# A change to a kernel

A Trainium2 kernel in raw Bass. Each change is traced through the code before it is run; then its result is given, and at the end why.

## The inputs

The reference program's inputs, by name, type and shape:

~~~text
x: float32 [4, 512, 256]
ctx_1024: float32 [4, 64, 256]
L0_attn_q_weight: float32 [256, 16, 16]
L0_attn_v_weight: float32 [256, 16, 16]
L0_attn_out_w: float32 [256, 256]
L0_attn_out_b: float32 [256]
L0_xattn_Wq: float32 [256, 1024]
L0_xattn_bq: float32 [1024]
L0_xattn_Wk: float32 [256, 1024]
L0_xattn_bk: float32 [1024]
L0_xattn_Wv: float32 [256, 1024]
L0_xattn_bv: float32 [1024]
L0_xattn_Wo: float32 [1024, 256]
L0_xattn_bo: float32 [256]
L0_ffn_Ws: float32 [256, 8]
L0_ffn_bs: float32 [8]
L0_ffn_W1: float32 [8, 256, 1024]
L0_ffn_b1: float32 [8, 1024]
L0_ffn_W2: float32 [8, 1024, 256]
L0_ffn_b2: float32 [8, 256]
~~~

## The kernel

This version passes the check below. Parts that the changes do not touch are left out, as marked.

~~~python
def build_program(nc, A, out):
    import concourse.bass as bass
    from concourse import mybir
    from concourse.alu_op_type import AluOpType as ALU
    from contextlib import ExitStack
    import numpy as np
    F32, F32R, BF16 = mybir.dt.float32, mybir.dt.float32r, mybir.dt.bfloat16
    I32, U32 = mybir.dt.int32, mybir.dt.uint32
    ACT = mybir.ActivationFunctionType
    AX = mybir.AxisListType
    P = 128
    T, B, D = A["x"].shape
    ROWS = T * B
    NT = ROWS // P
    NJ = B // P
    MC = D // P
    HS = A["L0_attn_q_weight"].shape[1]
    HD = D // HS
    CB, CK, _ = A["ctx_1024"].shape
    HX = 16
    DK = A["L0_xattn_Wq"].shape[1] // HX
    HK = HX * CK
    NC = HX * DK // P
    E = A["L0_ffn_Ws"].shape[1]
    CAP = ROWS // E
    F = A["L0_ffn_W1"].shape[2]
    FC = F // P
    NH = CAP // P
    PAIRS = [(0, 1), (1, 2), (2, 3), (0, 2), (1, 3), (0, 3)]
    NP = len(PAIRS)
    NBITS = 30
    SEARCHES = NBITS // 2
    EPS = 1e-5
    NV = 5
# ... lines 35 to 37 left out
    xn3_dram = nc.dram_tensor("xn3_rows", (ROWS, D), F32, kind="Internal").ap()
# ... lines 39 to 78 left out
    ctx = ExitStack()
    with ctx:
        sem = lambda name: ctx.enter_context(nc.semaphore(name))
        def region(tensors, stack=None):
            got = [(stack or ctx).enter_context(nc.sbuf_tensor(n, s, d)) for n, s, d in tensors]
            return got if len(got) > 1 else got[0]
        def overlay(*sets):
# ... lines 86 to 89 left out
            for k in order[:-1]:
                with ExitStack() as turn:
                    got[k] = [turn.enter_context(nc.sbuf_tensor(n, s, d)) for n, s, d in sets[k]]
            got[order[-1]] = [ctx.enter_context(nc.sbuf_tensor(n, s, d)) for n, s, d in sets[order[-1]]]
            return [got[k] for k in range(len(sets))]
        ident, mask16 = region([("ident", [P, P], F32), ("mask16", [P, P], F32)])
# ... lines 96 to 99 left out
        bias_cols, b1_cols = region([("bias_cols", [P, 3 * NC], F32), ("b1_cols", [P, E * FC], F32)])
# ... lines 101 to 112 left out
        (X,), (onehot, iota_rep, xg) = overlay(
            [("X", [P, NT, D], F32)],
            [("onehot", [P, 2, P, NT], BF16), ("iota_rep", [P, P, NT], BF16), ("xg", [P, 2, NH, D], F32)])
# ... lines 116 to 122 left out
        (H_hi, H_lo), attn, (W2_hi, W2_lo), (_, W2_raw) = overlay(
            [("H_hi", [P, CB, NC, D], F32R), ("H_lo", [P, CB, NC, D], F32R)],
            [("xn1", [P, T, D], F32), ("xnT", [P, MC, T, P], F32), ("q", [P, 2, T, D], F32),
             ("dif0", [P, NP, D], F32), ("sq", [P, NP, D], F32), ("acc", [P, T, D], F32),
             ("wqa", [P, MC, D], F32), ("wva", [P, MC, D], F32),
             ("owa", [P, MC, D], F32), ("owT", [P, MC, D], F32), ("Nw", [P, MC, D], F32),
             ("MTs", [P, MC, P], F32), ("dist", [P, NP, HS], F32), ("ex", [P, NP, HS], F32),
             ("den", [P, T, HS], F32), ("rden", [P, T, HS], F32),
             ("Wk", [P, MC, HK], F32), ("ctx_sb", [P, 2, D], F32), ("bias_raw", [3 * NC, P], F32),
             ("b1_raw", [E * FC, P], F32),
             ("outb_bc", [P, D], F32), ("Wq", [P, MC, HK], F32)],
            [("W2_hi", [P, 4, FC, D], F32R), ("W2_lo", [P, 4, FC, D], F32R)],
            [("beside2", [P, 4, FC, D], F32), ("W2_raw", [P, 4, FC, D], F32)])
        (xn1, xnT, q, dif0, sq, acc, wqa, wva, owa, owT, Nw, MTs, dist, ex, den, rden, Wk, ctx_sb,
         bias_raw, b1_raw, outb_bc, Wq) = attn
        dif = [dif0[:], Wq[:].rearrange("p a n -> p (a n)")[:, 0:NP * D].rearrange("p (a n) -> p a n", a=NP)]
        (WqT, mixT, _, ctxT, Wv, Wo), late, ffn = overlay(
# ... lines 140 to 153 left out
        prob, xn2, xT_hi, xT_lo, xn3, PT_hi, PT_lo = late
        (xgT_hi, xgT_lo, hbuf, ybuf, keys, thr, trial, base, reached, flags, step_i, cnt, gt, eq,
         rank_gt, rank_eq, ones_f, offs, vals, vals_h, posm, second, list_sb, rest, b2_bc, logits, rowmax) = ffn
        banks = [ctx.enter_context(nc.psum_tensor(f"bank{i}", [P, 512], F32)) for i in range(8)]
        ld_x = [sem(f"ld_x{j}") for j in range(NJ)]
        ld = {n: sem(f"ld_{n}") for n in ("cols", "ctx", "wqa", "attw", "outb", "small", "wq", "wk", "wv")}
        xn3_stored = sem("xn3_stored")
        x2_stored = sem("x2_stored")
        ident_ready, consts_ready, ones_ready = sem("ident_ready"), sem("consts_ready"), sem("ones_ready")
        pool_order, dve_order = sem("pool_order"), sem("dve_order")
        full = [sem(f"full{b}") for b in range(8)]
        cols_ready, ctxT_ready, owT_ready, MT_ready, Nw_ready = (
            sem(n) for n in ("cols_ready", "ctxT_ready", "owT_ready", "MT_ready", "Nw_ready"))
        WqT_ready, bq_placed, kv_ready = (
            sem(n) for n in ("WqT_ready", "bq_placed", "kv_ready"))
        G_hi_ready, G_ready = (sem(n) for n in ("G_hi_ready", "G_ready"))
        V_zeroed, V_ready = (sem(n) for n in ("V_zeroed", "V_ready"))
        H_hi_ready, H_ready = sem("H_hi_ready"), sem("H_ready")
        var1_ready, rstd1_ready, xn1_ready, xnT_ready, q_ready = (
            sem(n) for n in ("var1_ready", "rstd1_ready", "xn1_ready", "xnT_ready", "q_ready"))
        dif_ready, sq_ready, dist_ready, ex_ready, weighted, summed, scaled, mixed, mixT_ready = (
            sem(n) for n in ("dif_ready", "sq_ready", "dist_ready", "ex_ready", "weighted", "summed", "scaled",
                             "mixed", "mixT_ready"))
        xb_ready, x1_ready, var2_ready, rstd2_ready = (
            sem(n) for n in ("xb_ready", "x1_ready", "var2_ready", "rstd2_ready"))
        turns = [("cols", 7, cols_ready, 2), ("ctxT", 4, ctxT_ready, 1)]
        turns += [(f"T0{m}", m, xnT_ready, m + 1) for m in range(MC)]
        turns += [(f"q0{m}", 2 + m, q_ready, m + 1) for m in range(2)]
        turns += [("owT", 5, owT_ready, 1), ("MT", 6, MT_ready, 1), ("WqT0", 7, WqT_ready, 1), ("N", 5, Nw_ready, 1),
                  ("WqT1", 6, WqT_ready, 2), ("WqT2", 7, WqT_ready, 3), ("WqT3", 5, WqT_ready, 4)]
        def chunk_turns(c):
            K_next = [(f"KT{c + 1}", 4, kv_ready, 2 * c + 4)] if c + 1 < NC else []
            return (K_next + [(f"G{c}{m}", 5 + (MC * c + m) % 3, G_ready, MC * c + m + 1) for m in range(MC)]
                    + [(f"VT{c}", 4, V_ready, 2 * c + 2)])
        CHUNKS_AT = {0: (0,), 1: (1,), 2: (2,), 3: (3, 4), 4: (5, 6, 7)}
        def block_turns(what, j):
            bank, by = {"T": (0, xnT_ready), "M": (0, mixT_ready), "q": (2, q_ready), "y": (2, x1_ready)}[what]
            return [(f"{what}{j}{m}", bank + m, by, 2 * j + m + 1) for m in range(2)]
        turns += [("KT0", 4, kv_ready, 2)]
        for s in range(NJ + 1):
            if s + 1 < NJ:
                turns += block_turns("T", s + 1) + block_turns("q", s + 1)
            turns += chunk_turns(CHUNKS_AT[s][0])
            if s >= 1:
                turns += block_turns("M", s - 1) + block_turns("y", s - 1)
            for c in CHUNKS_AT[s][1:]:
                turns += chunk_turns(c)
        part1 = len(turns)
        for c in range(NC):
            turns += [(f"H{c}{m}", (5, 7)[m], H_ready, 2 * c + m + 1) for m in range(2)]
# ... lines 204 to 206 left out
        for what, b, by, count in turns:
# ... lines 208 to 212 left out
        def bank_free(what):
            b, _, before = where[what]
            if before:
                nc.tensor.wait_ge(*before)
            return banks[b]
        def bank_full(eng, what):
            b, n, _ = where[what]
            eng.wait_ge(full[b], n + 1)
            return banks[b]
        def filled(mm, what):
            mm.then_inc(full[where[what][0]], 1)
        block = ctx.enter_context(nc.Block())
        v3 = lambda ap, a: ap.rearrange("p (a n) -> p a n", a=a)
# ... lines 226 to 230 left out
        def sp_part1(sp):
            def load_x(j):
                sp.dma_start(X[:, j::NJ, :], x_rows[:, j::NJ, :]).then_inc(ld_x[j], 16)
            load_x(0)
            sp.dma_start(wqa[:], wq_s).then_inc(ld["wqa"], 16)
            load_x(1)
            sp.dma_start(ctx_sb[:], ctx_rows).then_inc(ld["ctx"], 16)
            sp.dma_start(owa[:], ow_s).then_inc(ld["attw"], 16)
            sp.dma_start(wva[:], wv_s).then_inc(ld["attw"], 16)
            sp.dma_start(Wq[:], chunked(A["L0_xattn_Wq"])).then_inc(ld["wq"], 16)
            sp.dma_start(Wk[:], chunked(A["L0_xattn_Wk"])).then_inc(ld["wk"], 16)
            load_x(2)
            load_x(3)
            sp.dma_start(Wv[:], chunked(A["L0_xattn_Wv"])).then_inc(ld["wv"], 16)
            sp.dma_start(Wo[:], chunked(A["L0_xattn_Wo"])).then_inc(xn3_stored, 16)
        def pool_constants(pool, order):
# ... lines 247 to 253 left out
        def pool_tables(pool, order):
            g = nc.gpsimd
            order(g.memset(mask16[:], 1.0 / HD ** 0.5))
            m16 = mask16[:].rearrange("p (a n) -> p a n", n=HD)
            order(g.affine_select(out=m16, in_=m16, compare_op=ALU.is_ge, fill=0.0, base=0,
                                  pattern=[[-HD, P // HD], [0, HD]], channel_multiplier=1))
            order(g.affine_select(out=m16, in_=m16, compare_op=ALU.is_ge, fill=0.0, base=HD - 1,
                                  pattern=[[HD, P // HD], [0, HD]], channel_multiplier=-1))
            order(g.memset(blk_ones[:], 1.0))
            b16 = blk_ones[:].rearrange("p (a n) -> p a n", n=NT)
            order(g.affine_select(out=b16, in_=b16, compare_op=ALU.is_ge, fill=0.0, base=0,
# ... lines 265 to 280 left out
        def pool_part1(pool, order):
            g = nc.gpsimd
            def inverse_std(tiles, var_ready, n, done):
                pool.wait_ge(var_ready, n)
                order(g.tensor_scalar(rstd[:, tiles], mv[:, tiles, 1], EPS, None, ALU.add))
                k = len(range(*tiles.indices(NT)))
                order(g.tensor_tensor(rstd[:, tiles], rstd[:, tiles], neg_half[:, 0:k], ALU.pow))
                order(g.tensor_tensor(nmean[:, tiles], mv[:, tiles, 0], rstd[:, tiles], ALU.mult))
                g.tensor_scalar(nmean[:, tiles], nmean[:, tiles], -1.0, None, ALU.mult).then_inc(done, 1)
            inverse_std(slice(0, NT, NJ), var1_ready, 1, rstd1_ready)
            pool_tables(pool, order)
            inverse_std(slice(1, NT, NJ), var1_ready, 2, rstd1_ready)
            pool.wait_ge(ld["outb"], 16)
            for s in range(NJ):
                if s >= 1:
                    pool.wait_ge(scaled, s)
                    g.tensor_tensor(acc[:], acc[:], q[:, (s - 1) % 2], ALU.add).then_inc(mixed, 1)
                if s + 2 < NJ:
                    inverse_std(slice(s + 2, NT, NJ), var1_ready, s + 3, rstd1_ready)
                pool.wait_ge(xn1_ready, T * (s + 1))
                g.tensor_tensor(X[:, s::NJ, :], X[:, s::NJ, :],
                                outb_bc[:].unsqueeze(1).to_broadcast([P, T, D]), ALU.add).then_inc(xb_ready, 1)
# ... lines 303 to 309 left out
            inverse_std(slice(NJ - 2, NT, NJ), var2_ready, NJ - 1, rstd2_ready)
            inverse_std(slice(NJ - 1, NT, NJ), var2_ready, NJ, rstd2_ready)
        def pair_sums(eng, w, order):
            order(eng.tensor_tensor(acc[:, 0:2, :], w[:, 0:2, :], w[:, 3:5, :], ALU.add))
            order(eng.tensor_tensor(acc[:, 2:4, :], w[:, 1:3, :], w[:, 3:5, :], ALU.add))
            order(eng.tensor_tensor(acc[:, 1:3, :], acc[:, 1:3, :], w[:, 0:3:2, :], ALU.subtract))
            return eng.tensor_tensor(acc[:, 0:4:3, :], acc[:, 0:4:3, :], w[:, 5:6, :].to_broadcast([P, 2, D]), ALU.add)
        def act_part1(act):
            a = nc.scalar
            def normalise(j):
# ... lines 320 to 326 left out
            def xnT_evac(j):
                for m in range(MC):
                    ps = bank_full(act, f"T{j}{m}")
                    a.activation(xnT[:, m], v3(ps[:], T), ACT.Copy).then_inc(xnT_ready, 1)
            def q_evac(j, *halves):
                if j >= 2:
                    act.wait_ge(mixed, j - 1)
                for m in halves or range(2):
                    ps = bank_full(act, f"q{j}{m}")
                    a.activation(q[:, j % 2, 2 * m:2 * m + 2], v3(ps[:], 2), ACT.Copy).then_inc(q_ready, 1)
            def squares(j):
                act.wait_ge(dif_ready, j + 1)
                if j >= 1:
                    act.wait_ge(dist_ready, j)
                a.activation(sq[:], dif[j % 2], ACT.Square).then_inc(sq_ready, 1)
            def weights_of(j):
                act.wait_ge(dist_ready, j + 1)
                if j >= 1:
                    act.wait_ge(weighted, j)
                a.activation(ex[:], dist[:], ACT.Exp, scale=-1.0 / HD ** 0.5).then_inc(ex_ready, 1)
            def K_evac(c):
                ps = bank_full(act, f"KT{c}")
                if c == 0:
# ... lines 350 to 357 left out
            def K_ahead(c):
                if c + 1 < NC:
                    K_evac(c + 1)
            def V_evac(c):
                ps = bank_full(act, f"VT{c}")
                for h in range(2):
                    s = slice(h * DK, (h + 1) * DK)
                    a.activation(V_bd[s, c, :, h, :], v3(ps[s, 0:CB * CK], CB), ACT.Identity,
                                 bias=bias_cols[s, 2 * NC + c:2 * NC + c + 1]).then_inc(V_ready, 1)
            def G_evac(c):
                for m in range(MC):
                    ps = bank_full(act, f"G{c}{m}")
                    a.activation(G_hi[:, :, m, c * P:(c + 1) * P], v3(ps[:], CB), ACT.Copy,
                                 scale=DK ** -0.5).then_inc(G_hi_ready, 1)
                V_evac(c)
            act.wait_ge(ident_ready, 1)
            a.activation(warm[:], ident[:, 0:1], ACT.Exp)
            for k, name in enumerate(("L0_xattn_bq", "L0_xattn_bk", "L0_xattn_bv")):
# ... lines 376 to 380 left out
            act.dma_start(bs_bc[:], row_broadcast(A["L0_ffn_bs"], E)).then_inc(ld["small"], 16)
            act.dma_start(ws_sb[:], chunked(A["L0_ffn_Ws"])).then_inc(ld["small"], 16)
            act.wait_ge(ld_x[0], 16)
            xnT_evac(0)
            ps = bank_full(act, "ctxT")
            a.activation(ctxT[:], v3(ps[:], MC), ACT.Copy).then_inc(ctxT_ready, 1)
            normalise(1)
            q_evac(0)
            ps = bank_full(act, "owT")
            a.activation(owT[:], v3(ps[:], MC), ACT.Copy).then_inc(owT_ready, 1)
            xnT_evac(1)
            ps = bank_full(act, "cols")
            a.activation(bias_cols[:], ps[:, 0:3 * NC], ACT.Copy).then_inc(cols_ready, 1)
            a.activation(b1_cols[:], ps[:, 32:32 + E * FC], ACT.Copy).then_inc(cols_ready, 1)
            ps = bank_full(act, "N")
            a.activation(Nw[:], v3(ps[:], MC), ACT.Copy).then_inc(Nw_ready, 1)
            squares(0)
            weights_of(0)
            K_evac(0)
            for s in range(NJ + 1):
                if 1 <= s and s + 1 < NJ:
                    xnT_evac(s + 1)
                if 1 <= s < NJ:
                    squares(s)
                if s + 1 < NJ:
                    q_evac(s + 1, 0)
                if 1 <= s < NJ:
                    weights_of(s)
                if s + 1 < NJ:
                    q_evac(s + 1, 1)
                K_ahead(CHUNKS_AT[s][0])
                G_evac(CHUNKS_AT[s][0])
                if s >= 1:
                    for m in range(MC):
                        ps = bank_full(act, f"M{s - 1}{m}")
                        a.activation(mixT[:, m], v3(ps[:], T), ACT.Copy).then_inc(mixT_ready, 1)
                if s + 2 < NJ:
                    normalise(s + 2)
                for c in CHUNKS_AT[s][1:]:
                    K_ahead(c)
                    G_evac(c)
        def dve_part1(dve, order):
            v = nc.vector
            def statistics(j, var_ready):
                for t in range(T):
                    ins = v.bn_stats(stats[:, t * NJ + j, :], X[:, t * NJ + j, :])
                order(ins)
                for t in range(T):
                    ins = v.bn_aggr(mv[:, t * NJ + j, :], stats[:, t * NJ + j, :])
                ins.then_inc(var_ready, 1)
            def low_parts(c):
                for m in range(MC):
                    ps = bank_full(dve, f"G{c}{m}")
                    dve.wait_ge(G_hi_ready, MC * c + m + 1)
                    s = slice(c * P, (c + 1) * P)
                    v.scalar_tensor_tensor(out=G_lo[:, :, m, s], in0=v3(ps[:], CB), scalar=DK ** -0.5,
                                           in1=raw(G_hi[:, :, m, s]), op0=ALU.mult, op1=ALU.subtract).then_inc(G_ready, 1)
            def WqT_evac(k):
                ps = v3(bank_full(dve, f"WqT{k}")[:], 2)
                for c in range(2):
                    ins = v.tensor_scalar(WqT[:, 2 * k + c, 0:D - 1], ps[:, c, 0:D - 1], ps[:, c, D - 1:D], None,
                                          ALU.subtract)
                ins.then_inc(WqT_ready, 1)
            def add_residual(j):
                dve.wait_ge(xb_ready, j + 1)
                for m in range(2):
                    ps = bank_full(dve, f"y{j}{m}")
                    rows = X[:, 2 * m * NJ + j:(2 * m + 1) * NJ + j + 1:NJ, :]
                    v.tensor_tensor(rows, v3(ps[:], 2), rows, ALU.add).then_inc(x1_ready, 1)
            def statistics2(j):
                dve.wait_ge(x1_ready, 2 * (j + 1))
                statistics(j, var2_ready)
            def scale(j):
                dve.wait_ge(summed, j + 1)
                v.tensor_tensor(by_head(acc[:]), by_head(acc[:]),
                                rden[:].rearrange("p a h -> p (a h)").unsqueeze(2).to_broadcast([P, T * HS, HD]),
                                ALU.mult).then_inc(scaled, 1)
            by_head = lambda ap: ap.rearrange("p a (h d) -> p (a h) d", d=HD)
            for j in range(2):
                dve.wait_ge(ld_x[j], 16)
                statistics(j, var1_ready)
            dve.wait_ge(consts_ready, 1)
            v.tensor_copy(trials_i[:], trials_f[:]).then_inc(ones_ready, 1)
            ps = bank_full(dve, "MT")
            v.tensor_tensor(MTs[:], v3(ps[:, 0:MC * P], MC), mask16[:].unsqueeze(1).to_broadcast([P, MC, P]),
                            ALU.mult).then_inc(MT_ready, 1)
            for s in range(NJ + 1):
                if s < NJ:
                    Q, w = q[:, s % 2], dif[s % 2]
                    dve.wait_ge(q_ready, 2 * (s + 1))
                    if s == 1:
                        dve.wait_ge(WqT_ready, NC // 2)
                    v.tensor_tensor(w[:, 0:3], Q[:, 1:4], Q[:, 0:3], ALU.subtract)
                    v.tensor_tensor(w[:, 3:5], Q[:, 2:4], Q[:, 0:2], ALU.subtract)
                    v.tensor_tensor(w[:, 5:6], Q[:, 3:4], Q[:, 0:1], ALU.subtract).then_inc(dif_ready, 1)
                if s == 0:
                    dve.wait_ge(cols_ready, 1)
                    v.tensor_copy(WqT[:, :, D - 1], bias_cols[:, 0:NC]).then_inc(bq_placed, 1)
                    for k in range(NC // 2):
                        WqT_evac(k)
                if 2 <= s < NJ:
                    add_residual(s - 2)
                if 1 <= s < NJ:
                    scale(s - 1)
                if 2 <= s < NJ:
                    statistics2(s - 2)
                if s < NJ:
                    if s + 2 < NJ:
                        dve.wait_ge(ld_x[s + 2], 16)
                        statistics(s + 2, var1_ready)
                    dve.wait_ge(sq_ready, s + 1)
                    if s >= 1:
                        dve.wait_ge(ex_ready, s)
                    v.tensor_reduce(dist[:].rearrange("p a h -> p (a h)"),
                                    sq[:].rearrange("p a (h d) -> p (a h) d", d=HD), AX.X, ALU.add).then_inc(dist_ready, 1)
                    dve.wait_ge(ex_ready, s + 1)
                    v.tensor_tensor(den[:, 0:2], ex[:, 0:2], ex[:, 3:5], ALU.add)
                    order(v.tensor_tensor(den[:, 2:4], ex[:, 1:3], ex[:, 3:5], ALU.add))
                    order(v.tensor_tensor(den[:, 1:3], den[:, 1:3], ex[:, 0:3:2], ALU.add))
                    order(v.tensor_tensor(den[:, 0:4:3], den[:, 0:4:3], ex[:, 5:6].to_broadcast([P, 2, HS]), ALU.add))
                    order(v.tensor_scalar(den[:], den[:], 1.0, None, ALU.add))
                    order(v.reciprocal(rden[:], den[:]))
                    order(v.tensor_scalar(rden[:, 2:4], rden[:, 2:4], -1.0, None, ALU.mult))
                    v.tensor_tensor(by_head(w), by_head(w),
                                    ex[:].rearrange("p a h -> p (a h)").unsqueeze(2).to_broadcast([P, NP * HS, HD]),
                                    ALU.mult).then_inc(weighted, 1)
                low_parts(CHUNKS_AT[s][0])
                if s == NJ - 1:
                    dve.wait_ge(weighted, NJ)
                    dve.wait_ge(full[1], where[f"M{NJ - 2}1"][1] + 1)
                    pair_sums(v, dif[s % 2], order).then_inc(summed, 1)
                    scale(s)
                    dve.wait_ge(scaled, NJ)
                    v.tensor_tensor(acc[:], acc[:], q[:, s % 2], ALU.add).then_inc(mixed, 1)
                if s >= NJ - 1:
                    add_residual(s - 1)
                    statistics2(s - 1)
                for c in CHUNKS_AT[s][1:]:
                    low_parts(c)
        def pe_part1(pe):
            t = nc.tensor
            def xn_transpose(j):
                pe.wait_ge(xn1_ready, T * (j + 1))
                for m in range(MC):
                    ps = bank_free(f"T{j}{m}")
                    for r in range(T):
                        mm = t.transpose(ps[:, r * P:(r + 1) * P], xn1[:, r, m * P:(m + 1) * P], ident[:])
                    filled(mm, f"T{j}{m}")
# ... lines 529 to 553 left out
            def WqT_transpose(k):
                ps = bank_free(f"WqT{k}")
                for c in (2 * k, 2 * k + 1):
                    for m in range(MC):
                        o = (c % 2) * D + m * P
                        mm = t.transpose(ps[:, o:o + P], Wq[:, m, c * P:(c + 1) * P], ident[:])
                filled(mm, f"WqT{k}")
# ... lines 561 to 565 left out
            def K_ahead(c):
                if c + 1 < NC:
                    K_product(c + 1)
            def V_product(c):
                if c == 0:
                    pe.wait_ge(ld["wv"], 16)
                ps = bank_free(f"VT{c}")
                for m in range(MC):
                    mm = t.matmul(ps[:, 0:CB * CK], Wv[:, m, c * P:(c + 1) * P], ctxT[:, m], start=m == 0, stop=m == MC - 1)
                filled(mm, f"VT{c}")
            def G_product(c):
                pe.wait_ge(kv_ready, 2 * (c + 1))
                kT = kv_bd[:, c % 2].rearrange("p b h k -> p (b h k)")
                for m in range(MC):
                    ps = bank_free(f"G{c}{m}")
                    filled(t.matmul(ps[:], WqT[:, c, m * P:(m + 1) * P], kT, start=True, stop=True), f"G{c}{m}")
                V_product(c)
            pe.wait_ge(ident_ready, 1)
            xn_transpose(0)
            pe.wait_ge(ld["ctx"], 16)
            ps = bank_free("ctxT")
            for m in range(MC):
                for k in range(2):
                    o = m * CB * CK + k * P
                    mm = t.transpose(ps[:, o:o + P], ctx_sb[:, k, m * P:(m + 1) * P], ident[:])
            filled(mm, "ctxT")
            pe.wait_ge(ld["wqa"], 16)
            q_product(0)
            pe.wait_ge(ld["attw"], 32)
            ps = bank_free("owT")
            for m in range(MC):
                for k in range(MC):
                    mm = t.transpose(ps[:, m * D + k * P:m * D + (k + 1) * P], owa[:, k, m * P:(m + 1) * P], ident[:])
            filled(mm, "owT")
            ps = bank_free("MT")
            for m in range(MC):
                for k in range(MC):
                    s = slice(m * P, (m + 1) * P)
                    mm = t.matmul(ps[:, s], wva[:, k, s], wqa[:, k, s], start=k == 0, stop=k == MC - 1)
            filled(mm, "MT")
            xn_transpose(1)
            pe.wait_ge(ld["cols"], 64)
            ps = bank_free("cols")
            t.transpose(ps[:, 0:3 * NC], bias_raw[:], ident[0:3 * NC, 0:3 * NC])
            filled(t.transpose(ps[:, 32:32 + E * FC], b1_raw[:], ident[0:E * FC, 0:E * FC]), "cols")
            pe.wait_ge(ld["wq"], 16)
            WqT_transpose(0)
            pe.wait_ge(MT_ready, 1)
            pe.wait_ge(owT_ready, 1)
            ps = bank_free("N")
            for m in range(MC):
                mm = t.matmul(ps[:, m * D:(m + 1) * D], MTs[:, m], owT[:, m], start=True, stop=True)
            filled(mm, "N")
            for k in range(1, NC // 2):
                WqT_transpose(k)
            pe.wait_ge(ld["wk"], 16)
            pe.wait_ge(ctxT_ready, 1)
            K_product(0)
            pe.wait_ge(WqT_ready, NC // 2)
            pe.wait_ge(bq_placed, 1)
            pe.wait_ge(Nw_ready, 1)
            for s in range(NJ + 1):
                if 1 <= s and s + 1 < NJ:
                    xn_transpose(s + 1)
                if s + 1 < NJ:
                    q_product(s + 1)
                K_ahead(CHUNKS_AT[s][0])
                G_product(CHUNKS_AT[s][0])
                if s >= 1:
                    mix_transpose(s - 1)
                    y_product(s - 1)
                for c in CHUNKS_AT[s][1:]:
                    K_ahead(c)
                    G_product(c)
        LEAD_T, LEAD, LAG = 3, 2, 1
        steps = lambda a, b: [At(0, k, NJ) for k in range(a, b)]
        DONE = LAG + 1
        STEPS = steps(-LEAD_T, NT + DONE)
        H_STEPS = STEPS[:LEAD_T + 1]
        H_BEFORE, H_BEFORE_ACT, H_BEFORE_EXP = ((0, 1), (2, 3), (4, 5), (6, 7)), ((0, 1), (2, 3), (5,), (7,)), {-2: 4, -1: 6}
        def run_steps(step, H_chunk=None, H_before=H_BEFORE):
# ... lines 647 to 815 left out
        PLACES = 4
# ... lines 817 to 825 left out
        def half(nth):
            e, j = nth // 4, nth % 4
            W = slice(j, j + 1) if j < 2 else slice((j - 2) * FC // 2, (j - 1) * FC // 2)
# ... lines 829 to 1063 left out
        EXPERTS = [At(0, e, 2) for e in range(-2, E)]
# ... lines 1065 to 1181 left out
        def dve_part4(dve, order):
# ... lines 1183 to 1192 left out
            LOW_AT = [[(2, 3)], [(1, 4)], [(2, 4)], [(1, 5)], [(2, 5), (1, 6)], [(2, 6), (1, 7)], [(2, 7)], []]
# ... lines 1194 to 1273 left out
def kernel(**inputs):
# ... lines 1275 to 1280 left out
    for name, a in inputs.items():
        a = np.ascontiguousarray(a)
        arrays[f"in_{name}"] = a
        A[name] = nc.dram_tensor(f"in_{name}", a.shape, mybir.dt.from_np(a.dtype), kind="ExternalInput").ap()
    out = nc.dram_tensor("out_x", inputs["x"].shape, mybir.dt.float32, kind="ExternalOutput").ap()
# ... lines 1286 to 1288 left out
~~~

## The check

Each version is built for the chip and then run in the instruction-level simulator with its race detector on. The run must end, and the outputs must be finite and agree with the reference within bounds. A version can fail by a data race, a semaphore race, a deadlock, NaN or inf, wrong values, a read of memory that it has not written, or a refusal by the build. The simulator fills memory that was never written with NaN and refuses most reads of bytes that still belong to an earlier tile.

## Change 1, to the kernel above

~~~diff
--- before.py
+++ after.py
@@ -26,7 +26,7 @@
     F = A["L0_ffn_W1"].shape[2]
     FC = F // P
     NH = CAP // P
-    PAIRS = [(0, 1), (1, 2), (2, 3), (0, 2), (1, 3), (0, 3)]
+    PAIRS = [(0, 1), (0, 2), (0, 3), (2, 3), (1, 3), (1, 2)]
     NP = len(PAIRS)
     NBITS = 30
     SEARCHES = NBITS // 2
@@ -126,14 +126,13 @@
              ("dif0", [P, NP, D], F32), ("sq", [P, NP, D], F32), ("acc", [P, T, D], F32),
              ("wqa", [P, MC, D], F32), ("wva", [P, MC, D], F32),
              ("owa", [P, MC, D], F32), ("owT", [P, MC, D], F32), ("Nw", [P, MC, D], F32),
-             ("MTs", [P, MC, P], F32), ("dist", [P, NP, HS], F32), ("ex", [P, NP, HS], F32),
-             ("den", [P, T, HS], F32), ("rden", [P, T, HS], F32),
+             ("MTs", [P, MC, P], F32), ("dist", [P, NP, HS], F32),
              ("Wk", [P, MC, HK], F32), ("ctx_sb", [P, 2, D], F32), ("bias_raw", [3 * NC, P], F32),
              ("b1_raw", [E * FC, P], F32),
              ("outb_bc", [P, D], F32), ("Wq", [P, MC, HK], F32)],
             [("W2_hi", [P, 4, FC, D], F32R), ("W2_lo", [P, 4, FC, D], F32R)],
             [("beside2", [P, 4, FC, D], F32), ("W2_raw", [P, 4, FC, D], F32)])
-        (xn1, xnT, q, dif0, sq, acc, wqa, wva, owa, owT, Nw, MTs, dist, ex, den, rden, Wk, ctx_sb,
+        (xn1, xnT, q, dif0, sq, acc, wqa, wva, owa, owT, Nw, MTs, dist, Wk, ctx_sb,
          bias_raw, b1_raw, outb_bc, Wq) = attn
         dif = [dif0[:], Wq[:].rearrange("p a n -> p (a n)")[:, 0:NP * D].rearrange("p (a n) -> p a n", a=NP)]
         (WqT, mixT, _, ctxT, Wv, Wo), late, ffn = overlay(
@@ -154,12 +153,20 @@
         prob, xn2, xT_hi, xT_lo, xn3, PT_hi, PT_lo = late
         (xgT_hi, xgT_lo, hbuf, ybuf, keys, thr, trial, base, reached, flags, step_i, cnt, gt, eq,
          rank_gt, rank_eq, ones_f, offs, vals, vals_h, posm, second, list_sb, rest, b2_bc, logits, rowmax) = ffn
-        banks = [ctx.enter_context(nc.psum_tensor(f"bank{i}", [P, 512], F32)) for i in range(8)]
+        bank = lambda i: ctx.enter_context(nc.psum_tensor(f"bank{i}", [P, 512], F32))
+        banks = [bank(0), bank(1)]
+        q_banks = ctx.enter_context(nc.psum_tensor("q_banks", [P, T, D], F32))
+        banks += [q_banks[:, 2 * m:2 * m + 2].rearrange("p a n -> p (a n)") for m in range(2)]
+        banks += [bank(i) for i in range(4, 8)]
+        ex = banks[7][:, 0:(NP + 1) * HS].rearrange("p (a h) -> p a h", h=HS)
+        den = banks[7][:, 128:128 + T * HS].rearrange("p (a h) -> p a h", h=HS)
+        rden = banks[7][:, 256:256 + T * HS].rearrange("p (a h) -> p a h", h=HS)
         ld_x = [sem(f"ld_x{j}") for j in range(NJ)]
         ld = {n: sem(f"ld_{n}") for n in ("cols", "ctx", "wqa", "attw", "outb", "small", "wq", "wk", "wv")}
         xn3_stored = sem("xn3_stored")
         x2_stored = sem("x2_stored")
-        ident_ready, consts_ready, ones_ready = sem("ident_ready"), sem("consts_ready"), sem("ones_ready")
+        ident_ready, mask_ready, consts_ready, ones_ready = (
+            sem(n) for n in ("ident_ready", "mask_ready", "consts_ready", "ones_ready"))
         pool_order, dve_order = sem("pool_order"), sem("dve_order")
         full = [sem(f"full{b}") for b in range(8)]
         cols_ready, ctxT_ready, owT_ready, MT_ready, Nw_ready = (
@@ -176,28 +183,38 @@
                              "mixed", "mixT_ready"))
         xb_ready, x1_ready, var2_ready, rstd2_ready = (
             sem(n) for n in ("xb_ready", "x1_ready", "var2_ready", "rstd2_ready"))
-        turns = [("cols", 7, cols_ready, 2), ("ctxT", 4, ctxT_ready, 1)]
+        turns = [("ctxT", 4, ctxT_ready, 1), ("owT", 5, owT_ready, 1), ("MT", 6, MT_ready, 1)]
         turns += [(f"T0{m}", m, xnT_ready, m + 1) for m in range(MC)]
-        turns += [(f"q0{m}", 2 + m, q_ready, m + 1) for m in range(2)]
-        turns += [("owT", 5, owT_ready, 1), ("MT", 6, MT_ready, 1), ("WqT0", 7, WqT_ready, 1), ("N", 5, Nw_ready, 1),
-                  ("WqT1", 6, WqT_ready, 2), ("WqT2", 7, WqT_ready, 3), ("WqT3", 5, WqT_ready, 4)]
-        def chunk_turns(c):
-            K_next = [(f"KT{c + 1}", 4, kv_ready, 2 * c + 4)] if c + 1 < NC else []
-            return (K_next + [(f"G{c}{m}", 5 + (MC * c + m) % 3, G_ready, MC * c + m + 1) for m in range(MC)]
-                    + [(f"VT{c}", 4, V_ready, 2 * c + 2)])
+        turns += [(f"q0{m}", 2 + m, dif_ready, 1) for m in range(2)]
+        turns += [("cols", 7, cols_ready, 2), ("WqT0", 5, WqT_ready, 1), ("WqT1", 6, WqT_ready, 2)]
         CHUNKS_AT = {0: (0,), 1: (1,), 2: (2,), 3: (3, 4), 4: (5, 6, 7)}
+        LOW_PARTS_AT = {0: (), 1: (0, 1), 2: (2,), 3: (3, 4), 4: (5, 6, 7)}
+        def K_turns(c):
+            return [(f"KT{c}", 4, kv_ready, 2 * c + 2)] if c < NC else []
+        def G_turns(c):
+            return [(f"G{c}{m}", 5 + m, G_ready, MC * c + m + 1) for m in range(MC)]
+        def V_turns(c):
+            return [(f"VT{c}", 4, V_ready, 2 * c + 2)]
         def block_turns(what, j):
-            bank, by = {"T": (0, xnT_ready), "M": (0, mixT_ready), "q": (2, q_ready), "y": (2, x1_ready)}[what]
-            return [(f"{what}{j}{m}", bank + m, by, 2 * j + m + 1) for m in range(2)]
-        turns += [("KT0", 4, kv_ready, 2)]
+            bank, by = {"T": (0, xnT_ready), "M": (0, mixT_ready), "q": (2, dif_ready), "y": (0, x1_ready)}[what]
+            return [(f"{what}{j}{m}", bank + m, by, j + 1 if what == "q" else 2 * j + m + 1) for m in range(2)]
+        turns += block_turns("T", 1) + [("WqT2", 5, WqT_ready, 3), ("WqT3", 6, WqT_ready, 4)]
+        turns += block_turns("q", 1) + [("N", 7, Nw_ready, 1)] + K_turns(0)
         for s in range(NJ + 1):
-            if s + 1 < NJ:
-                turns += block_turns("T", s + 1) + block_turns("q", s + 1)
-            turns += chunk_turns(CHUNKS_AT[s][0])
+            first, more = CHUNKS_AT[s][0], CHUNKS_AT[s][1:]
+            turns += K_turns(first + 1)
+            if 1 <= s and s + 1 < NJ:
+                turns += block_turns("T", s + 1)
+            turns += G_turns(first)
+            if 1 <= s and s + 1 < NJ:
+                turns += block_turns("q", s + 1)
             if s >= 1:
-                turns += block_turns("M", s - 1) + block_turns("y", s - 1)
-            for c in CHUNKS_AT[s][1:]:
-                turns += chunk_turns(c)
+                turns += block_turns("M", s - 1)
+            turns += V_turns(first)
+            if s >= 1:
+                turns += block_turns("y", s - 1)
+            for c in more:
+                turns += K_turns(c + 1) + G_turns(c) + V_turns(c)
         part1 = len(turns)
         for c in range(NC):
             turns += [(f"H{c}{m}", (5, 7)[m], H_ready, 2 * c + m + 1) for m in range(2)]
@@ -233,14 +250,14 @@
                 sp.dma_start(X[:, j::NJ, :], x_rows[:, j::NJ, :]).then_inc(ld_x[j], 16)
             load_x(0)
             sp.dma_start(wqa[:], wq_s).then_inc(ld["wqa"], 16)
-            load_x(1)
             sp.dma_start(ctx_sb[:], ctx_rows).then_inc(ld["ctx"], 16)
             sp.dma_start(owa[:], ow_s).then_inc(ld["attw"], 16)
             sp.dma_start(wva[:], wv_s).then_inc(ld["attw"], 16)
+            load_x(1)
+            load_x(2)
             sp.dma_start(Wq[:], chunked(A["L0_xattn_Wq"])).then_inc(ld["wq"], 16)
+            load_x(3)
             sp.dma_start(Wk[:], chunked(A["L0_xattn_Wk"])).then_inc(ld["wk"], 16)
-            load_x(2)
-            load_x(3)
             sp.dma_start(Wv[:], chunked(A["L0_xattn_Wv"])).then_inc(ld["wv"], 16)
             sp.dma_start(Wo[:], chunked(A["L0_xattn_Wo"])).then_inc(xn3_stored, 16)
         def pool_constants(pool, order):
@@ -257,8 +274,10 @@
             m16 = mask16[:].rearrange("p (a n) -> p a n", n=HD)
             order(g.affine_select(out=m16, in_=m16, compare_op=ALU.is_ge, fill=0.0, base=0,
                                   pattern=[[-HD, P // HD], [0, HD]], channel_multiplier=1))
-            order(g.affine_select(out=m16, in_=m16, compare_op=ALU.is_ge, fill=0.0, base=HD - 1,
-                                  pattern=[[HD, P // HD], [0, HD]], channel_multiplier=-1))
+            g.affine_select(out=m16, in_=m16, compare_op=ALU.is_ge, fill=0.0, base=HD - 1,
+                            pattern=[[HD, P // HD], [0, HD]], channel_multiplier=-1).then_inc(mask_ready, 1)
+        def pool_more_tables(pool, order):
+            g = nc.gpsimd
             order(g.memset(blk_ones[:], 1.0))
             b16 = blk_ones[:].rearrange("p (a n) -> p a n", n=NT)
             order(g.affine_select(out=b16, in_=b16, compare_op=ALU.is_ge, fill=0.0, base=0,
@@ -290,13 +309,14 @@
             inverse_std(slice(0, NT, NJ), var1_ready, 1, rstd1_ready)
             pool_tables(pool, order)
             inverse_std(slice(1, NT, NJ), var1_ready, 2, rstd1_ready)
+            pool_more_tables(pool, order)
+            for j in range(2, NJ):
+                inverse_std(slice(j, NT, NJ), var1_ready, j + 1, rstd1_ready)
             pool.wait_ge(ld["outb"], 16)
             for s in range(NJ):
                 if s >= 1:
                     pool.wait_ge(scaled, s)
                     g.tensor_tensor(acc[:], acc[:], q[:, (s - 1) % 2], ALU.add).then_inc(mixed, 1)
-                if s + 2 < NJ:
-                    inverse_std(slice(s + 2, NT, NJ), var1_ready, s + 3, rstd1_ready)
                 pool.wait_ge(xn1_ready, T * (s + 1))
                 g.tensor_tensor(X[:, s::NJ, :], X[:, s::NJ, :],
                                 outb_bc[:].unsqueeze(1).to_broadcast([P, T, D]), ALU.add).then_inc(xb_ready, 1)
@@ -310,10 +330,10 @@
             inverse_std(slice(NJ - 2, NT, NJ), var2_ready, NJ - 1, rstd2_ready)
             inverse_std(slice(NJ - 1, NT, NJ), var2_ready, NJ, rstd2_ready)
         def pair_sums(eng, w, order):
-            order(eng.tensor_tensor(acc[:, 0:2, :], w[:, 0:2, :], w[:, 3:5, :], ALU.add))
-            order(eng.tensor_tensor(acc[:, 2:4, :], w[:, 1:3, :], w[:, 3:5, :], ALU.add))
-            order(eng.tensor_tensor(acc[:, 1:3, :], acc[:, 1:3, :], w[:, 0:3:2, :], ALU.subtract))
-            return eng.tensor_tensor(acc[:, 0:4:3, :], acc[:, 0:4:3, :], w[:, 5:6, :].to_broadcast([P, 2, D]), ALU.add)
+            order(eng.tensor_tensor(acc[:, 0:4:3, :], w[:, 0:3:2, :], w[:, 1:4:2, :], ALU.add))
+            order(eng.tensor_tensor(acc[:, 1:3, :], w[:, 5:6, :].to_broadcast([P, 2, D]), w[:, 4:0:-3, :], ALU.add))
+            order(eng.tensor_tensor(acc[:, 0:4:3, :], acc[:, 0:4:3, :], w[:, 2:5:2, :], ALU.add))
+            return eng.tensor_tensor(acc[:, 1:3, :], acc[:, 1:3, :], w[:, 0:4:3, :], ALU.subtract)
         def act_part1(act):
             a = nc.scalar
             def normalise(j):
@@ -343,7 +363,8 @@
                 act.wait_ge(dist_ready, j + 1)
                 if j >= 1:
                     act.wait_ge(weighted, j)
-                a.activation(ex[:], dist[:], ACT.Exp, scale=-1.0 / HD ** 0.5).then_inc(ex_ready, 1)
+                a.activation(ex[:, NP], dist[:, 0], ACT.Exp, scale=-1.0 / HD ** 0.5)
+                a.activation(ex[:, 0:NP], dist[:], ACT.Exp, scale=-1.0 / HD ** 0.5).then_inc(ex_ready, 1)
             def K_evac(c):
                 ps = bank_full(act, f"KT{c}")
                 if c == 0:
@@ -369,7 +390,6 @@
                     ps = bank_full(act, f"G{c}{m}")
                     a.activation(G_hi[:, :, m, c * P:(c + 1) * P], v3(ps[:], CB), ACT.Copy,
                                  scale=DK ** -0.5).then_inc(G_hi_ready, 1)
-                V_evac(c)
             act.wait_ge(ident_ready, 1)
             a.activation(warm[:], ident[:, 0:1], ACT.Exp)
             for k, name in enumerate(("L0_xattn_bq", "L0_xattn_bk", "L0_xattn_bv")):
@@ -381,44 +401,49 @@
             act.dma_start(bs_bc[:], row_broadcast(A["L0_ffn_bs"], E)).then_inc(ld["small"], 16)
             act.dma_start(ws_sb[:], chunked(A["L0_ffn_Ws"])).then_inc(ld["small"], 16)
             act.wait_ge(ld_x[0], 16)
-            xnT_evac(0)
             ps = bank_full(act, "ctxT")
             a.activation(ctxT[:], v3(ps[:], MC), ACT.Copy).then_inc(ctxT_ready, 1)
+            ps = bank_full(act, "owT")
+            a.activation(owT[:], v3(ps[:], MC), ACT.Copy).then_inc(owT_ready, 1)
+            xnT_evac(0)
             normalise(1)
             q_evac(0)
-            ps = bank_full(act, "owT")
-            a.activation(owT[:], v3(ps[:], MC), ACT.Copy).then_inc(owT_ready, 1)
-            xnT_evac(1)
             ps = bank_full(act, "cols")
             a.activation(bias_cols[:], ps[:, 0:3 * NC], ACT.Copy).then_inc(cols_ready, 1)
             a.activation(b1_cols[:], ps[:, 32:32 + E * FC], ACT.Copy).then_inc(cols_ready, 1)
+            squares(0)
+            xnT_evac(1)
+            normalise(2)
+            weights_of(0)
+            q_evac(1)
             ps = bank_full(act, "N")
             a.activation(Nw[:], v3(ps[:], MC), ACT.Copy).then_inc(Nw_ready, 1)
-            squares(0)
-            weights_of(0)
             K_evac(0)
             for s in range(NJ + 1):
+                first, more = CHUNKS_AT[s][0], CHUNKS_AT[s][1:]
+                K_ahead(first)
                 if 1 <= s and s + 1 < NJ:
                     xnT_evac(s + 1)
                 if 1 <= s < NJ:
                     squares(s)
-                if s + 1 < NJ:
+                G_evac(first)
+                if 1 <= s and s + 1 < NJ:
                     q_evac(s + 1, 0)
                 if 1 <= s < NJ:
                     weights_of(s)
-                if s + 1 < NJ:
+                if 1 <= s and s + 1 < NJ:
                     q_evac(s + 1, 1)
-                K_ahead(CHUNKS_AT[s][0])
-                G_evac(CHUNKS_AT[s][0])
                 if s >= 1:
                     for m in range(MC):
                         ps = bank_full(act, f"M{s - 1}{m}")
                         a.activation(mixT[:, m], v3(ps[:], T), ACT.Copy).then_inc(mixT_ready, 1)
-                if s + 2 < NJ:
+                V_evac(first)
+                if 1 <= s and s + 2 < NJ:
                     normalise(s + 2)
-                for c in CHUNKS_AT[s][1:]:
+                for c in more:
                     K_ahead(c)
                     G_evac(c)
+                    V_evac(c)
         def dve_part1(dve, order):
             v = nc.vector
             def statistics(j, var_ready):
@@ -453,58 +478,74 @@
             def scale(j):
                 dve.wait_ge(summed, j + 1)
                 v.tensor_tensor(by_head(acc[:]), by_head(acc[:]),
-                                rden[:].rearrange("p a h -> p (a h)").unsqueeze(2).to_broadcast([P, T * HS, HD]),
+                                rden.rearrange("p a h -> p (a h)").unsqueeze(2).to_broadcast([P, T * HS, HD]),
                                 ALU.mult).then_inc(scaled, 1)
             by_head = lambda ap: ap.rearrange("p a (h d) -> p (a h) d", d=HD)
-            for j in range(2):
+            def differences(s):
+                Q, w = q[:, s % 2], dif[s % 2]
+                dve.wait_ge(q_ready, 2 * (s + 1))
+                if s == 1:
+                    dve.wait_ge(WqT_ready, NC // 2)
+                v.tensor_tensor(w[:, 0:3], q_banks[:, 1:4], Q[:, 0:1].to_broadcast([P, 3, D]), ALU.subtract)
+                v.tensor_tensor(w[:, 3:5], q_banks[:, 3:4].to_broadcast([P, 2, D]), Q[:, 2:0:-1], ALU.subtract)
+                v.tensor_tensor(w[:, 5:6], q_banks[:, 2:3], Q[:, 1:2], ALU.subtract).then_inc(dif_ready, 1)
+            def distances(s):
+                dve.wait_ge(sq_ready, s + 1)
+                if s >= 1:
+                    dve.wait_ge(ex_ready, s)
+                v.tensor_reduce(dist[:].rearrange("p a h -> p (a h)"),
+                                sq[:].rearrange("p a (h d) -> p (a h) d", d=HD), AX.X, ALU.add).then_inc(dist_ready, 1)
+            def weigh(s):
+                dve.wait_ge(ex_ready, s + 1)
+                for t, first, step in ((0, 0, 1), (1, 4, 1), (2, 1, 2), (3, 2, 1)):
+                    ins = v.tensor_reduce(den[:, t], ex[:, first:first + 2 * step + 1:step].rearrange("p a h -> p h a"),
+                                          AX.X, ALU.add)
+                order(ins)
+                order(v.tensor_scalar(den, den, 1.0, None, ALU.add))
+                order(v.reciprocal(rden, den))
+                v.tensor_scalar(rden[:, 2:4], rden[:, 2:4], -1.0, None, ALU.mult)
+                w = dif[s % 2]
+                v.tensor_tensor(by_head(w), by_head(w),
+                                ex[:, 0:NP].rearrange("p a h -> p (a h)").unsqueeze(2).to_broadcast([P, NP * HS, HD]),
+                                ALU.mult).then_inc(weighted, 1)
+            for j in range(NJ):
                 dve.wait_ge(ld_x[j], 16)
                 statistics(j, var1_ready)
+                if j == 1:
+                    dve.wait_ge(mask_ready, 1)
+                    ps = bank_full(dve, "MT")
+                    v.tensor_tensor(MTs[:], v3(ps[:, 0:MC * P], MC), mask16[:].unsqueeze(1).to_broadcast([P, MC, P]),
+                                    ALU.mult).then_inc(MT_ready, 1)
+            differences(0)
+            dve.wait_ge(cols_ready, 1)
+            v.tensor_copy(WqT[:, :, D - 1], bias_cols[:, 0:NC]).then_inc(bq_placed, 1)
+            WqT_evac(0)
+            distances(0)
+            WqT_evac(1)
+            weigh(0)
+            WqT_evac(2)
+            WqT_evac(3)
             dve.wait_ge(consts_ready, 1)
             v.tensor_copy(trials_i[:], trials_f[:]).then_inc(ones_ready, 1)
-            ps = bank_full(dve, "MT")
-            v.tensor_tensor(MTs[:], v3(ps[:, 0:MC * P], MC), mask16[:].unsqueeze(1).to_broadcast([P, MC, P]),
-                            ALU.mult).then_inc(MT_ready, 1)
-            for s in range(NJ + 1):
-                if s < NJ:
-                    Q, w = q[:, s % 2], dif[s % 2]
-                    dve.wait_ge(q_ready, 2 * (s + 1))
-                    if s == 1:
-                        dve.wait_ge(WqT_ready, NC // 2)
-                    v.tensor_tensor(w[:, 0:3], Q[:, 1:4], Q[:, 0:3], ALU.subtract)
-                    v.tensor_tensor(w[:, 3:5], Q[:, 2:4], Q[:, 0:2], ALU.subtract)
-                    v.tensor_tensor(w[:, 5:6], Q[:, 3:4], Q[:, 0:1], ALU.subtract).then_inc(dif_ready, 1)
-                if s == 0:
-                    dve.wait_ge(cols_ready, 1)
-                    v.tensor_copy(WqT[:, :, D - 1], bias_cols[:, 0:NC]).then_inc(bq_placed, 1)
-                    for k in range(NC // 2):
-                        WqT_evac(k)
+            for s in range(1, NJ + 1):
+                low = LOW_PARTS_AT[s]
                 if 2 <= s < NJ:
                     add_residual(s - 2)
-                if 1 <= s < NJ:
+                if s < NJ:
+                    differences(s)
+                    if s == 1:
+                        low_parts(low[0])
+                        low = low[1:]
                     scale(s - 1)
-                if 2 <= s < NJ:
-                    statistics2(s - 2)
-                if s < NJ:
-                    if s + 2 < NJ:
-                        dve.wait_ge(ld_x[s + 2], 16)
-                        statistics(s + 2, var1_ready)
-                    dve.wait_ge(sq_ready, s + 1)
-                    if s >= 1:
-                        dve.wait_ge(ex_ready, s)
-                    v.tensor_reduce(dist[:].rearrange("p a h -> p (a h)"),
-                                    sq[:].rearrange("p a (h d) -> p (a h) d", d=HD), AX.X, ALU.add).then_inc(dist_ready, 1)
-                    dve.wait_ge(ex_ready, s + 1)
-                    v.tensor_tensor(den[:, 0:2], ex[:, 0:2], ex[:, 3:5], ALU.add)
-                    order(v.tensor_tensor(den[:, 2:4], ex[:, 1:3], ex[:, 3:5], ALU.add))
-                    order(v.tensor_tensor(den[:, 1:3], den[:, 1:3], ex[:, 0:3:2], ALU.add))
-                    order(v.tensor_tensor(den[:, 0:4:3], den[:, 0:4:3], ex[:, 5:6].to_broadcast([P, 2, HS]), ALU.add))
-                    order(v.tensor_scalar(den[:], den[:], 1.0, None, ALU.add))
-                    order(v.reciprocal(rden[:], den[:]))
-                    order(v.tensor_scalar(rden[:, 2:4], rden[:, 2:4], -1.0, None, ALU.mult))
-                    v.tensor_tensor(by_head(w), by_head(w),
-                                    ex[:].rearrange("p a h -> p (a h)").unsqueeze(2).to_broadcast([P, NP * HS, HD]),
-                                    ALU.mult).then_inc(weighted, 1)
-                low_parts(CHUNKS_AT[s][0])
+                    if s >= 2:
+                        statistics2(s - 2)
+                    distances(s)
+                    weigh(s)
+                if s < NJ - 1:
+                    for c in low:
+                        low_parts(c)
+                    continue
+                low_parts(low[0])
                 if s == NJ - 1:
                     dve.wait_ge(weighted, NJ)
                     dve.wait_ge(full[1], where[f"M{NJ - 2}1"][1] + 1)
@@ -512,10 +553,9 @@
                     scale(s)
                     dve.wait_ge(scaled, NJ)
                     v.tensor_tensor(acc[:], acc[:], q[:, s % 2], ALU.add).then_inc(mixed, 1)
-                if s >= NJ - 1:
-                    add_residual(s - 1)
-                    statistics2(s - 1)
-                for c in CHUNKS_AT[s][1:]:
+                add_residual(s - 1)
+                statistics2(s - 1)
+                for c in low[1:]:
                     low_parts(c)
         def pe_part1(pe):
             t = nc.tensor
@@ -574,14 +614,13 @@
                     mm = t.matmul(ps[:, 0:CB * CK], Wv[:, m, c * P:(c + 1) * P], ctxT[:, m], start=m == 0, stop=m == MC - 1)
                 filled(mm, f"VT{c}")
             def G_product(c):
+                pe.wait_ge(WqT_ready, c // 2 + 1)
                 pe.wait_ge(kv_ready, 2 * (c + 1))
                 kT = kv_bd[:, c % 2].rearrange("p b h k -> p (b h k)")
                 for m in range(MC):
                     ps = bank_free(f"G{c}{m}")
                     filled(t.matmul(ps[:], WqT[:, c, m * P:(m + 1) * P], kT, start=True, stop=True), f"G{c}{m}")
-                V_product(c)
             pe.wait_ge(ident_ready, 1)
-            xn_transpose(0)
             pe.wait_ge(ld["ctx"], 16)
             ps = bank_free("ctxT")
             for m in range(MC):
@@ -589,54 +628,60 @@
                     o = m * CB * CK + k * P
                     mm = t.transpose(ps[:, o:o + P], ctx_sb[:, k, m * P:(m + 1) * P], ident[:])
             filled(mm, "ctxT")
-            pe.wait_ge(ld["wqa"], 16)
-            q_product(0)
             pe.wait_ge(ld["attw"], 32)
             ps = bank_free("owT")
             for m in range(MC):
                 for k in range(MC):
                     mm = t.transpose(ps[:, m * D + k * P:m * D + (k + 1) * P], owa[:, k, m * P:(m + 1) * P], ident[:])
             filled(mm, "owT")
+            pe.wait_ge(ld["wqa"], 16)
             ps = bank_free("MT")
             for m in range(MC):
                 for k in range(MC):
                     s = slice(m * P, (m + 1) * P)
                     mm = t.matmul(ps[:, s], wva[:, k, s], wqa[:, k, s], start=k == 0, stop=k == MC - 1)
             filled(mm, "MT")
-            xn_transpose(1)
+            xn_transpose(0)
+            q_product(0)
             pe.wait_ge(ld["cols"], 64)
             ps = bank_free("cols")
             t.transpose(ps[:, 0:3 * NC], bias_raw[:], ident[0:3 * NC, 0:3 * NC])
             filled(t.transpose(ps[:, 32:32 + E * FC], b1_raw[:], ident[0:E * FC, 0:E * FC]), "cols")
             pe.wait_ge(ld["wq"], 16)
             WqT_transpose(0)
+            WqT_transpose(1)
+            xn_transpose(1)
+            WqT_transpose(2)
+            WqT_transpose(3)
+            q_product(1)
             pe.wait_ge(MT_ready, 1)
             pe.wait_ge(owT_ready, 1)
             ps = bank_free("N")
             for m in range(MC):
                 mm = t.matmul(ps[:, m * D:(m + 1) * D], MTs[:, m], owT[:, m], start=True, stop=True)
             filled(mm, "N")
-            for k in range(1, NC // 2):
-                WqT_transpose(k)
             pe.wait_ge(ld["wk"], 16)
             pe.wait_ge(ctxT_ready, 1)
             K_product(0)
-            pe.wait_ge(WqT_ready, NC // 2)
             pe.wait_ge(bq_placed, 1)
-            pe.wait_ge(Nw_ready, 1)
             for s in range(NJ + 1):
+                first, more = CHUNKS_AT[s][0], CHUNKS_AT[s][1:]
+                K_ahead(first)
                 if 1 <= s and s + 1 < NJ:
                     xn_transpose(s + 1)
-                if s + 1 < NJ:
+                G_product(first)
+                if 1 <= s and s + 1 < NJ:
                     q_product(s + 1)
-                K_ahead(CHUNKS_AT[s][0])
-                G_product(CHUNKS_AT[s][0])
                 if s >= 1:
                     mix_transpose(s - 1)
+                V_product(first)
+                if s >= 1:
+                    pe.wait_ge(Nw_ready, 1)
                     y_product(s - 1)
-                for c in CHUNKS_AT[s][1:]:
+                for c in more:
                     K_ahead(c)
                     G_product(c)
+                    V_product(c)
         LEAD_T, LEAD, LAG = 3, 2, 1
         steps = lambda a, b: [At(0, k, NJ) for k in range(a, b)]
         DONE = LAG + 1
~~~

### Trace

1. Hunks in diff order.
- `PAIRS` is reordered, still six pairs.
- `ex`, `den`, `rden` leave the SBUF overlay.
- Banks 2 and 3 become one tensor `q_banks`. `ex`, `den`, `rden` become views of `banks[7]`.
- `mask_ready` is a new semaphore.
- `turns` is rewritten: N goes from bank 5 to 7, G uses banks 5 and 6, y uses banks 0 and 1, and q is freed by `dif_ready`.
- The SP load order changes.
- The Pool tables split in two, and `inverse_std` for j=2,3 moves ahead.
- `pair_sums` is rewritten for the new pairs.
- ACT: `weights_of` makes two Exp writes, `V_evac` leaves `G_evac`, and the opening order changes.
- DVE: `differences`, `distances`, `weigh` and a new loop with `LOW_PARTS_AT`.
- PE: new opening order, `V_product` split out, a `WqT_ready` wait per chunk.

2. Sizes. N fills a bank as `v3(ps[:], MC)`, and MC = D/128, so MC*D = 512 gives D = 256 and MC = 2. T = 4, so `q_banks` is 4*256*4 = 4096 bytes, two banks, and `banks` still has eight entries. For the bank 7 views to stay apart, 7*HS must not pass 128. With HS = 16, `ex` holds columns 0:112, `den` 128:192, `rden` 256:320.

3. Pair algebra. The pairs are 0:(0,1), 1:(0,2), 2:(0,3), 3:(2,3), 4:(1,3), 5:(1,2). `differences` writes q1-q0, q2-q0, q3-q0, then q3-q2, q3-q1, then q2-q1, which matches. `weigh` sums ex 0,1,2 for token 0; 4,5,6 for token 1, slot 6 being a copy of pair 0; 1,3,5 for token 2; 2,3,4 for token 3. Each set holds the pairs of its token. In `pair_sums`, rows 0 and 3 get w0+w1+w2 and w2+w3+w4. Rows 1 and 2 get w5+w4-w0 and w5+w1-w3. Row 2's true sum is its negative for q0-q2, q1-q2, q3-q2, that is -(w1+w5-w3), and `rden[:, 2:4]` is negated. Row 3 is negated likewise. The signs hold.

4. Is each operand legal? The Trainium skill's PSUM page allows a VectorE instruction at most one tensor input from PSUM. `differences` reads `q_banks` against SBUF `Q`; the weighting reads `ex` against SBUF `w`; `scale` reads `rden` against SBUF `acc`. All have one. Writes are fp32. Pool's `pair_sums` uses only `w` and `acc`, so no printed Pool line touches PSUM. The negative steps `2:0:-1` and `4:0:-3` give in-range rows 2,1 and 4,1.

5. Are the q banks safe? q1 reuses banks 2 and 3 after `dif_ready` >= 1. `differences(0)` waits `q_ready` >= 2, which comes after both ACT evacuations of q0. Both readers are therefore done before that increment, and this closes.

6. Bank 7, the users. The turns on it are "cols" (freed by `cols_ready` 2), then `("N", 7, Nw_ready, 1)`, then H. `ex`, `den` and `rden` are not turns; nothing in the table speaks of them. Does any other line keep N away from them during s = 0?

7. PE's path to N runs `WqT_transpose(2)`, `WqT_transpose(3)`, `q_product(1)`, `pe.wait_ge(MT_ready, 1)`, `pe.wait_ge(owT_ready, 1)`, `bank_free("N")`. The last waits `cols_ready` >= 2. WqT3 on bank 6 waits `WqT_ready` >= 2, raised by DVE's `WqT_evac(1)`, which stands before `weigh(0)`. q1's banks need `dif_ready` >= 1, and its operand comes from `xnT_evac(1)`, which ACT does before `weights_of(0)`. The body of `q_product` is left out; whatever it reads of block 1's transposed input is produced at that point. No printed wait between asks for `ex_ready`, `weighted` or `scaled`.

8. The other side. ACT goes `xnT_evac(1)`, `normalise(2)`, `weights_of(0)`, `q_evac(1)`, then reads N. `weights_of(0)` waits only `dist_ready` >= 1 and writes bank 7 columns 0:112. `weigh(0)` waits `ex_ready` >= 1, then reads `ex` and writes `den` and `rden`. None of them waits on `full[7]` for N. So PE's matmuls into columns 0:512 and the ACT and DVE accesses of the same bank and partitions are unordered, in both directions. The skill's PSUM page says any two of these engines on one bank and quadrant at once raise a collision, whatever the columns; here the bytes overlap as well.

9. Could values survive by luck? If N lands before the Exp, ACT's later read of N takes `ex` in columns 0:112. If N lands after `weigh(0)`, `rden` is lost. `scale(0)` reads `rden` at s = 1 after `low_parts(0)`, which waits for G00, and PE issues G00 after N. So `scale(0)` reads `rden` only after N has been written. An N landing between the Exp and the `rden` write spoils `ex` or `den`, and DVE's `rden` write spoils N's columns 256:320 unless ACT has already read them. No order keeps both tensors whole: `weigh(0)` reads `ex` after writing `rden`, so N must follow that last read to leave `ex` intact, and then it destroys `rden`. If N precedes the Exp, Nw is spoiled.

10. Later use of bank 7. `weights_of(1)` waits `dist_ready` >= 2, which DVE raises after `scale(0)`, so those two are ordered. H01's free condition is only `Nw_ready`, but PE issues `y_product(3)` first, whose mixed input needs `mixed` 4, after DVE's `scale(3)`; the body of `mix_transpose` is left out, so that chain is read from the semaphore names only.

11. Other places.
- `MTs` reads `mask16` after `mask_ready`, raised by the last `affine_select`, and Pool's earlier steps go through `order`.
- y on banks 0 and 1 follows M there, freed by `mixT_ready`; T3 then waits `x1_ready`, which `add_residual(0)` supplies first thing at s = 2.
- G1 waits `G_ready` >= 2, from `low_parts(0)` at DVE s = 1, which needs only G0 and `G_hi_ready`. ACT at s = 1 reaches `weights_of(1)` after `q_evac(2, 0)`, whose wait `mixed` >= 1 follows `scale(0)`. No cycle shows.
- The last `rden` scaling lacks `order`, but `scale` waits `summed`, which follows `weighted` from the later DVE instruction.

12. Weighing. The build and the waits look satisfiable. The fault met first is at s = 0 in bank 7: PE's N against ACT's `ex` and DVE's `den` and `rden`, with no ordering wait on any schedule. Wrong values would follow without a detector, but the race detector should report the unordered accesses first. The forecast is a data race in PSUM bank 7.

Verdict before the run: it fails with a data race (chance of passing: 4 in 100).

### Result

The version failed with a data race.

~~~text
PsumBankConflict: PSUM bank conflict (core 0): PE WRITE(bank7) and the earlier Activation WRITE(bank7) both use PSUM bank 7, partitions 0-31, and nothing orders them: the earlier instruction is Activation instruction #34 and engine PE is only synchronized with Activation instructions through #28.
Prior Instruction I-718 : ACT Activation out=[dt.float32@bank7_set:[[512, 128], [1, 96]]] in=[dt.float32@dist_set:[[96, 128], [1, 96]], 0, -0.25, 0] func=ActivationFunctionType.Exp  update:S[ex_ready]++1
Current Instruction I-2701 :  PE Matmult wait:S[cols_ready]>=2 out=[dt.float32@bank7_set:[[512, 128], [1, 256]]] in=[dt.float32@owT_set:[[512, 128], [1, 256]], dt.float32@MTs_set:[[256, 128], [1, 128]]] start_tensor_calc=True stop_tensor_calc=True tile_size=(128, 128) tile_position=(0, 0) 
~~~

## Trying a fix

Step 8 found it: I-718, Activation #34, is the `ex` Exp; I-2701 is PE's N matmul, waiting only `cols_ready`>=2 and synchronized through #28. N needs a bank without live weights; bank 4 is free. H01 also needs an explicit wait for `rden`'s last read.

~~~diff
--- before.py
+++ after.py
@@ -187,5 +187,5 @@
         turns += [(f"T0{m}", m, xnT_ready, m + 1) for m in range(MC)]
         turns += [(f"q0{m}", 2 + m, dif_ready, 1) for m in range(2)]
-        turns += [("cols", 7, cols_ready, 2), ("WqT0", 5, WqT_ready, 1), ("WqT1", 6, WqT_ready, 2)]
+        turns += [("cols", 7, scaled, NJ), ("WqT0", 5, WqT_ready, 1), ("WqT1", 6, WqT_ready, 2)]
         CHUNKS_AT = {0: (0,), 1: (1,), 2: (2,), 3: (3, 4), 4: (5, 6, 7)}
         LOW_PARTS_AT = {0: (), 1: (0, 1), 2: (2,), 3: (3, 4), 4: (5, 6, 7)}
@@ -200,5 +200,5 @@
             return [(f"{what}{j}{m}", bank + m, by, j + 1 if what == "q" else 2 * j + m + 1) for m in range(2)]
         turns += block_turns("T", 1) + [("WqT2", 5, WqT_ready, 3), ("WqT3", 6, WqT_ready, 4)]
-        turns += block_turns("q", 1) + [("N", 7, Nw_ready, 1)] + K_turns(0)
+        turns += block_turns("q", 1) + [("N", 4, Nw_ready, 1)] + K_turns(0)
         for s in range(NJ + 1):
             first, more = CHUNKS_AT[s][0], CHUNKS_AT[s][1:]
~~~

N now follows `ctxT` on bank 4 and precedes KT0, in PE's own order; ACT evacuates N just before `K_evac(0)`, so no cycle arises. Bank 7 then holds `cols`, the weights and later H, and H01 waits for `scaled` 4, which follows the last `rden` read. The `full` counts come from the table. The remaining risk is a fault in the left-out lines that the first stop hid. Chance of passing: 83 in 100.

The patched version passed the check.

The pass bears out that N's place in bank 7 was the fault; the patched version was not run on a chip. N's move cures it and gives up that part of the change: KT0 now waits until ACT has evacuated N. "H01 also needs an explicit wait" does not hold if PE issues H01 after part 1, as the table lists it (the H code is left out): `G_product(7)` waits for `G_ready` 13 before G70, and DVE's `low_parts(6)` raises that count after DVE's own wait for `scaled` 4. The new wait on `scaled` then only repeats an order that already stands.

## Why change 1 failed

The Trainium skill's PSUM page gives the rule: two engines that use one bank and quadrant must be ordered, whatever the columns. Before the change the three tensors lay in SBUF, out of reach of the bank turns. A chip would be harmed too: the page reports `PSUM_COLLISION` for overlapping accesses, and here the bytes overlap as well. No chip run is shown.

The trace in hindsight. Steps 6 to 8 decided it, and they hold: bank 7's views are outside the turn table, and PE's path to N lacks a wait on the Exp. The message's 96 columns and scale -0.25 also confirm HS = 16, which step 2 only supposed, and HD = 16, and agree with the D = 256 that step 2 derived. The clash with `den` and `rden` follows from the code but is not named by the message. Steps 7 and 10 rested partly on left-out bodies, `q_product` and `mix_transpose`, and said so. The pair signs, q banks and wait cycles of steps 3, 5 and 11 are supported by the patched version, which leaves those lines as they were. Step 9's account of which values would be lost was not run.

To carry over. When a change places scratch views in a PSUM bank that a turn table also hands to matmuls, check that every turn on that bank is ordered, directly or through other waits, with the views' writers and readers, since the table's own waits cover only listed users.
